# A change to a kernel

A Trainium2 kernel in raw Bass. Each change is traced through the code before it is run; then its result is given, and at the end why.

## The inputs

The reference program's inputs, by name, type and shape:

~~~text
x: float32 [6250, 256]
src: int32 [100000]
dst: int32 [100000]
L0_gnn_W: float32 [256, 256]
L0_gnn_bias: float32 [256]
L0_mix_Wqkv: float32 [256, 768]
L0_mix_Wproj: float32 [256, 256]
L0_mix_bproj: float32 [256]
L0_mix_ln_g: float32 [256]
L0_mix_ln_b: float32 [256]
L0_mix_Wg1: float32 [256, 64]
L0_mix_bg1: float32 [64]
L0_mix_Wg2: float32 [64, 256]
L0_mix_bg2: float32 [256]
L0_ffn_attention_mask: float32 [8, 1, 1, 512]
L0_ffn_wr: float32 [256, 1]
L0_ffn_br: float32 [1]
L0_ffn_w1: float32 [256, 1024]
L0_ffn_b1: float32 [1024]
L0_ffn_w2: float32 [1024, 256]
L0_ffn_b2: float32 [256]
~~~

## The kernel

This version passes the check below. Parts that the changes do not touch are left out, as marked.

~~~python
import itertools
import struct
from contextlib import ExitStack, contextmanager
import concourse.bass as bass
from concourse import mybir
F32 = mybir.dt.float32
BF16 = mybir.dt.bfloat16
F16 = mybir.dt.float16
I32 = mybir.dt.int32
ALU = mybir.AluOpType
ACT = mybir.ActivationFunctionType
AX = mybir.AxisListType
NODES, C, EDGES = 6250, 256, 100000
P = 125
NW = NODES // P
NPAIR = NW // 2
EP, EC = 125, EDGES // 125
GH = C // 4
HID = 4 * C
HC = HID // 128
KEEP = NODES // 2 - 1
EPS = 1e-5
TILE = 128
COLS = 1024
LOGF = 10
NB = 34
GROUP = 2
GEDGE = GROUP * TILE
ROUND = NB // GROUP
HOTS = 8
NOH = HOTS * GROUP
NBLK = (EDGES + GEDGE - 1) // GEDGE
NROUND = NBLK // ROUND
assert NROUND * ROUND == NBLK
LAG = 2
HCH = 200
NHIST = EC // HCH
RUN = 4
COLBITS, ROWBITS = 13, 7
NOROW, NOWIN, BASE = 127, 63, 0x20000000
EMPTY = struct.unpack("<f", struct.pack("<I", BASE | NOWIN << COLBITS + ROWBITS | NOROW << COLBITS))[0]
PART = 2 * C
NEWTON = 3
TOP = 15
NPARTS = 3
DIGIT = 3
LEVELS = (1 << DIGIT) - 1
LOW = 17
TOP_STEPS, LOW_STEPS = 5, 6
SEARCH = TOP_STEPS + LOW_STEPS
IDX_PARTS = ((0, 4), (4, 8), (8, 12), (12, ROUND))
NB_KT = 2
PEEK_FROM, PEEK, PEEK_LEAD = 7, 17, 12
KMAX_AT = PEEK * (NPAIR - 1 - PEEK_FROM) + 8
HELD = 16
HIST_AT = (6, 14)
KEYS_AT = 28
MAINS_FIRST = (8, 16)
LEADS = (4, 9, 16)
XCH = 10
NXL = NW // XCH
EARLY = 768
KT_BANK = (4, 5)
EARLY_LOG = 8
SPRAY = 112
SPILL = 4
def gps_layer(nc, x, src, dst, W, bias, Wqkv, Wproj, bproj, ln_g, ln_b, Wg1, bg1, Wg2, bg2,
              wr, br, w1, b1, w2, b2, out):
    table = nc.dram_tensor("table", (NODES, PART), F16, kind="Internal").ap()
    ctx = ExitStack()
    with ctx:
        def sb(name, shape, dt=F32):
            return ctx.enter_context(nc.sbuf_tensor(name, shape, dt))
        def sem(name):
            return ctx.enter_context(nc.semaphore(name))
        bank = [ctx.enter_context(nc.psum_tensor(f"bank{i}", [128, 512], F32)) for i in range(8)]
        big_t = sb("big_t", [128, NW, C])
        big_g = sb("big_g", [128, NW, C])
        xnT = big_t[:, :, 0:2 * P].rearrange("p w (c n) -> p w c n", c=2)
# ... lines 80 to 88 left out
        qkv = gath[:, NB - 6:NB, :].rearrange("p s c -> p (s c)").bitcast(F32).rearrange("p (c n) -> p c n", c=2)
# ... lines 90 to 107 left out
        ident = sb("ident", [128, 128])
# ... lines 109 to 113 left out
        zeros = zeros_b[:, :].bitcast(F32)
        W_in = sb("W_in", [128, 2, C])
# ... lines 116 to 120 left out
        WT = sb("WT", [128, 2, C])
        WqT = sb("WqT", [128, 2, C])
        Wqc = sb("Wqc", [128, 2, C])
# ... lines 124 to 142 left out
        rstd = sb("rstd", [P, NW])
        nmr = sb("nmr", [P, NW])
# ... lines 145 to 169 left out
        row_f = lnb_wide[0:1, :, :].rearrange("p a c -> p (a c)")
        ones_b = sb("ones_b", [65, 128], BF16)
        rows_b = sb("rows_b", [65, C], BF16)
        rows_h = sb("rows_h", [65, C], BF16)
        row_part = Wg1_in[0:1, :, :].rearrange("p a c -> p (a c)").bitcast(BF16)
        ek = xn
        vv_all = sb("vv", [128, 2, 2, 129])
        vv = vv_all[0:P, :, :, :]
        rden = sb("rden", [128, 2])
        ctxn = lnb_wide
        xt = h_s
        hself = parts[:, 0:2, :, :].rearrange("p j a c -> p j (a c)")
        ogT = W_in[:, 1, 0:2 * P].rearrange("p (c n) -> p c n", c=2)
        xb = W_in[0:P, 0, :]
        xm = keyA[0:P, 0 * C:1 * C]
        wz1 = sb("wz1", [P, 1])
        agg = WT[0:P, 0, :]
        low = WT[0:P, 1, :]
        x1 = keyA[0:P, 1 * C:2 * C]
        z = keyA[0:P, 2 * C:3 * C]
        zw = keyA[0:P, 3 * C:4 * C]
        zT = vv_all[:, :, :, :].rearrange("p a b n -> p (a b n)")[:, 0:2 * P].rearrange("p (c n) -> p c n", c=2)
        hid = keyB[:, 0:HC * P].rearrange("p (k n) -> p k n", k=HC)
        mv2 = sb("mv2", [P, 2])
        rs2 = sb("rs2", [P, 3])
        wz = sb("wz", [P, NW])
        spent = spent_all[0:P, :]
        sel_i = spent[:, 0:NW].bitcast(I32)
# ... lines 198 to 204 left out
        want = sb("want", [P, 2])
        tmp1 = nwt[:, 0, 0:LEVELS]
        above = nwt[:, 1, 0:LEVELS + 1]
        coef = spent[:, 10 * NW:11 * NW]
        names = ("edges wload wmain const const2 wtp wev hotr hist stats normd rowsh wss wsc diag nwt bn bna bg1 kps cntp chain sortd "
                 "keyp tabs final issued outs xn tp hid main hgv gtp ghT gps gate hev split xstore "
                 "moved kT kmaxd cntd kmt kmx kmr kv ekv ctxp ctxd ctxn wqcp wqcd oh arrived visits freed due duerow selfused "
                 "op og pp xb xm sum xh low x1 st nt zed zwt ztp zT hp gelu yp yv base csum").split()
        s = {n: sem("s_" + n) for n in names}
        s_slot = [sem(f"s_slot{j}") for j in range(NB)]
        s_hself = [sem(f"s_hself{j}") for j in range(2)]
        s_xt = [sem(f"s_xt{j}") for j in range(2)]
        s_tab = [sem(f"s_tab{j}") for j in range(NPARTS)]
        s_idx = [sem(f"s_idx{j}") for j in range(len(IDX_PARTS))]
        s_x = [sem(f"s_in{j}") for j in range(NXL)]
        def tab_landed(m, n):
            return 32 * len(range(n, m, NPARTS))
# ... lines 222 to 225 left out
        def turned_x(m, ahead=1):
            n = ahead * 2 * P
            if m < HELD:
                flat = held[m // 8][:, m % 8 * 2 * P:m % 8 * 2 * P + n]
                return flat.rearrange("p (w c n) -> p w c n", w=ahead, c=2)
            return xnT[:, m:m + ahead, :, :]
        x_v = x.rearrange("(p w) c -> p w c", w=NW)
        out_v = out.rearrange("(p w) c -> p w c", w=NW)
        tab_v = table.rearrange("(p w) c -> p w c", w=NW)
        OUTW = 5
        row_parts = ((0, SPRAY), (SPRAY, P))
        def at_head(eng, first, end):
            return nc.Fori(first, end, engines=(eng.engine,), head_slot={eng.engine: 0})
        @contextmanager
        def counted(eng, name, first, end):
            count = eng.alloc_register(name)
            eng.reg_mov(count, first)
            nc.br(name + "_loop", engines=(eng.engine,))
            with nc.body(name + "_loop", valid_engines=(eng.engine,)):
                q = eng.snap(count, min_val=0, max_val=NBLK - 1)
                eng.reg_add(count, count, 1)
                yield q, count
                eng.br_lt(count, end, on_true=name + "_loop", on_false=name + "_end")
            nc.switch_bb(name + "_end")
        @block.sync
        def _(sp):
            halves = ((0, SPRAY), (SPRAY, P))
            for lo, hi in halves:
                sp.dma_start(e_int[lo:hi, :], src_v[lo:hi, :]).then_inc(s["edges"], 16)
            for lo, hi in halves:
                sp.dma_start(col_of[lo:hi, 0:EC], dst_v[lo:hi, :]).then_inc(s["edges"], 16)
            for q in range(NXL):
                for lo, hi in halves:
                    sp.dma_start(big_g[lo:hi, q * XCH:(q + 1) * XCH, :],
                                 x_v[lo:hi, q * XCH:(q + 1) * XCH, :]).then_inc(s_x[q], 16)
            late = [
                (proj[:, :, :], Wproj.rearrange("(c p) n -> p c n", p=128)),
# ... lines 263 to 267 left out
            for to, of in late:
                sp.dma_start(to, of).then_inc(s["wload"], 16)
            with nc.allow_non_contiguous_dma(reason="a short vector onto partitions"):
                sp.dma_start(b1_sb[:, :], b1.rearrange("(c p) -> p c", p=128)).then_inc(s["wload"], 16)
            sp.wait_ge(s["hist"], NHIST + 1)
            sp.wait_ge(s["xstore"], HELD)
            for n in range(2):
                sp.dma_start(big_t[:, n * 8:(n + 1) * 8, 0:2 * P],
                             held[n][:, 0:8 * 2 * P].rearrange("p (w c) -> p w c", w=8)).then_inc(s["moved"], 16)
            sp.wait_ge(s["moved"], 32)
            sp.wait_ge(s["kT"], HELD // 2)
            sp.dma_start(w1_sb[:, :, :], w1.rearrange("(c p) n -> p c n", p=128)).then_inc(s["wload"], 16)
            sp.dma_start(w2_sb[:, :, :], w2.rearrange("(c p) n -> p c n", p=128)).then_inc(s["wload"], 16)
            sp.wait_ge(s["due"], 1)
            sp.wait_ge(s["gate"], NW)
            sp.dma_start(due_row[0:1, :].rearrange("a (i k) -> a i k", k=ROUND), visits_due[0:NROUND, :]).then_inc(s["duerow"], 16)
            for m in range(NW):
                n = m % NPARTS
                sp.wait_ge(s["split"], m + 1)
                for lo, hi in row_parts:
                    sp.dma_start(tab_v[lo:hi, m, :], parts[lo:hi, n, :, :].rearrange("p a c -> p (a c)")).then_inc(s_tab[n], 16)
            sp.wait_ge(s["tabs"], 2)
            sp.sem_inc(s["freed"], ROUND - LAG)
            sp.wait_ge(s["duerow"], 16)
            def indices(i, part):
                lo, hi = IDX_PARTS[part]
                sp.dma_start(idx_stage[:, lo * GROUP:hi * GROUP],
                             col_of[:, bass.ds(i * NB + lo * GROUP, (hi - lo) * GROUP)]).then_inc(s_idx[part], 16)
            def landed(i, k):
                for j in range(k * GROUP, (k + 1) * GROUP):
                    sp.wait_ge(s_slot[j], i * 16 + 16)
                sp.sem_inc(s["arrived"], 1)
                due = sp.value_load(due_row[0:1, bass.ds(i * ROUND + k, 1)], min_val=1, max_val=NBLK + NW + HOTS)
                sp.wait_ge(s["visits"], due)
                sp.sem_inc(s["freed"], 1)
            for part in range(len(IDX_PARTS)):
# ... lines 304 to 311 left out
            for g in range(NW // OUTW):
                sp.wait_ge(s["final"], (g + 1) * OUTW)
                sp.dma_start(out_v[0:SPRAY, g * OUTW:(g + 1) * OUTW, :],
                             big_g[0:SPRAY, g * OUTW:(g + 1) * OUTW, :]).then_inc(s["outs"], 16)
            sp.wait_ge(s["outs"], 2 * 16 * (NW // OUTW))
        @block.gpsimd
        def _(g):
            g.iota(iota_i[:, :], pattern=[[1, 128]], base=0, channel_multiplier=0).then_inc(s["const"], 1)
            g.iota(part_i[:, :], pattern=[[0, 1]], base=0, channel_multiplier=1).then_inc(s["const"], 1)
            g.memset(ident[:, :], 0.0).then_inc(s["const"], 1)
            g.memset(ones[:, :], 1.0).then_inc(s["const"], 1)
            g.memset(zeros[:, :], 0.0).then_inc(s["const"], 1)
            g.memset(vv_all[:, :, :, 128:129], 1.0).then_inc(s["const"], 1)
            g.wait_ge(s["const"], 6)
            g.affine_select(out=ident[:, :], in_=ident[:, :], compare_op=ALU.not_equal, fill=1.0, base=0,
                            pattern=[[-1, 128]], channel_multiplier=1).then_inc(s["const2"], 1)
            g.affine_select(out=lower[:, :], in_=ones[:, 0:128], compare_op=ALU.is_gt, fill=0.0, base=0,
                            pattern=[[1, 128]], channel_multiplier=-1).then_inc(s["const2"], 1)
            g.affine_select(out=heads[:, :], in_=ones[:, 0:128], compare_op=ALU.is_ge, fill=0.0, base=0,
                            pattern=[[-32, 4], [0, 32]], channel_multiplier=1).then_inc(s["const2"], 1)
            g.wait_ge(s["const2"], 3)
            g.affine_select(out=heads[:, :], in_=heads[:, :], compare_op=ALU.is_ge, fill=0.0, base=31,
                            pattern=[[32, 4], [0, 32]], channel_multiplier=-1).then_inc(s["const2"], 1)
            g.tensor_copy(ident_b[:, :], ident[:, :]).then_inc(s["const2"], 1)
            g.wait_ge(s["const2"], 5)
            g.wait_ge(s["wsc"], 1)
            for o in range(2):
                g.tensor_scalar(diag[:, o, :], ident[:, :], wun[:, o:o + 1], None, ALU.mult).then_inc(s["diag"], 1)
                g.tensor_scalar(diag[:, 2 + o, :], ident[:, :], b_col[:, o:o + 1], None, ALU.mult).then_inc(s["diag"], 1)
            for m in range(NW):
                j, n = m % 2, m % NPARTS
# ... lines 343 to 346 left out
            g.wait_ge(s["tabs"], 2)
            with at_head(nc.gpsimd, 0, NROUND) as i:
                for part, (lo, hi) in enumerate(IDX_PARTS):
                    g.wait_ge(s_idx[part], i * 16 + 16)
                    for k in range(lo, hi):
                        if k == ROUND - 6 // GROUP:
                            g.wait_ge(s["ctxd"], 1)
                        g.wait_ge(s["freed"], i * ROUND + (k + 1))
                        g.sem_inc(s["issued"], 1)
                        for j in range(k * GROUP, (k + 1) * GROUP):
                            g.indirect_dma_start(
                                out=gath[:, j, :], out_offset=None, in_=table[:, :],
                                in_offset=bass.IndirectOffsetOnAxis(ap=idx_stage[:, j:j + 1],
                                                                    axis=0)).then_inc(s_slot[j], 16)
        @block.scalar
        def _(a):
# ... lines 363 to 373 left out
            with nc.allow_non_contiguous_dma(reason="two short vectors onto partitions"):
                a.dma_start(lng[:, :], ln_g.rearrange("(c p) -> p c", p=128)).then_inc(s["wmain"], 16)
                a.dma_start(lnb[:, :], ln_b.rearrange("(c p) -> p c", p=128)).then_inc(s["wmain"], 16)
                a.dma_start(b_col[:, :], bias.rearrange("(c p) -> p c", p=128)).then_inc(s["wmain"], 16)
                a.dma_start(bg1_t[:, :], bg1.rearrange("(p a) -> p a", a=1)).then_inc(s["wmain"], 16)
            def unused(of):
                return of[:, :, :].rearrange("p a c -> p (a c)").bitcast(BF16).rearrange("p (a c) -> p a c", a=SPILL)
            a.wait_ge(s["wmain"], 16 * 9)
            for o in range(2):
                a.activation(WT[:, o, :], W_in[:, o, :], ACT.Square, accum_out=wss[:, o:o + 1]).then_inc(s["wss"], 1)
            for w in range(NW):
                if w % XCH == 0:
# ... lines 386 to 397 left out
            for c in range(2):
                a.activation(Wg1_g[:, c, :], Wg1_in[:, c, :], ACT.Identity, scale=lng[:, c:c + 1]).then_inc(s["wev"], 1)
            a.wait_ge(s["wtp"], 1)
            a.activation(WT[:, :, :], bank[0][:, :].rearrange("p (c n) -> p c n", c=2), ACT.Copy).then_inc(s["wev"], 1)
            a.activation(WqT[:, :, :], bank[1][:, :].rearrange("p (c n) -> p c n", c=2), ACT.Copy).then_inc(s["wev"], 1)
            a.wait_ge(s["stats"], 1)
            def scaled(m):
                if m >= 2:
                    a.wait_ge(s["tp"], m - 1)
                a.activation(xn[:, m % 2, :], big_g[0:P, m, :], ACT.Identity, bias=nmr[:, m:m + 1],
                             scale=rstd[:, m:m + 1]).then_inc(s["xn"], 1)
            def stored(m):
                a.wait_ge(s["tp"], m + 1)
                if m == HELD:
                    a.wait_ge(s["hist"], NHIST + 1)
                a.activation(turned_x(m)[:, 0, :, :], bank[m % 2][:, 0:2 * P].rearrange("p (c n) -> p c n", c=2),
                             ACT.Copy).then_inc(s["xstore"], 1)
            def hidden_out(m):
                j = m % 2
                a.wait_ge(s["hid"], m + 1)
                a.activation(hg[:, j, :], bank[2][0:P, 0:GH], ACT.Identity,
                             scale=r2[:, m:m + 1]).then_inc(s["hgv"], 1)
            def activated(m):
                a.wait_ge(s["gtp"], m + 1)
                a.activation(hgT[0:GH, m % 2, :], bank[7][0:GH, 0:P], ACT.Gelu, bias=bg1_t[:, :]).then_inc(s["ghT"], 1)
            def gate_out(m):
                a.wait_ge(s["gps"], m + 1)
                a.activation(big_g[:, m, 0:2 * P], bank[6][:, 0:2 * P], ACT.Tanh, scale=0.5).then_inc(s["gate"], 1)
            scaled(0)
            scaled(1)
# ... lines 428 to 441 left out
            def h_out(m):
                j = m % 2
                n = m % NPARTS
                a.wait_ge(s["main"], m + 1)
                if m >= 2:
                    a.wait_ge(s["split"], m - 1)
                if m >= NPARTS:
                    a.wait_ge(s_tab[n], tab_landed(m, n))
                a.activation(h_s[:, j, :], bank[j][0:P, 0:C], ACT.Identity, scale=norm[:, m:m + 1])
                a.activation(parts[:, n, 0, :], bank[j][0:P, 0:C], ACT.Identity,
                             scale=norm[:, m:m + 1]).then_inc(s["hev"], 1)
            def exponents(m):
                j = m % 2
                a.wait_ge(s["kv"], m + 1)
                if m >= 2:
                    a.wait_ge(s["ctxp"], m - 1)
                a.activation(ek[:, j, :], bank[4 + j][0:P, 0:C], ACT.Exp).then_inc(s["ekv"], 1)
                a.activation(vv[:, j, :, 0:128], bank[4 + j][0:P, C:2 * C].rearrange("p (h n) -> p h n", h=2),
                             ACT.Copy).then_inc(s["ekv"], 1)
            a.wait_ge(s["normd"], 1)
            for n in range(0, MAINS_FIRST[0]):
                h_out(n)
            a.wait_ge(s["kmt"], 1)
            a.activation(row_f[:, :], bank[3][0:1, C:2 * C], ACT.Copy, scale=-1.0).then_inc(s["kmx"], 1)
            a.activation(table_of[:, :], zeros[0:P, 0:1], ACT.Exp)
            for n in range(*MAINS_FIRST):
                h_out(n)
            for m in range(NW):
                exponents(m)
                for n in range(MAINS_FIRST[1] + 2 * m, MAINS_FIRST[1] + 2 * m + 2):
                    if n < NW:
                        h_out(n)
            for n in range(NPARTS):
                a.wait_ge(s_tab[n], tab_landed(NW, n))
            def loads(m, j):
                a.wait_ge(s["selfused"], m + 1)
                a.dma_start(hself[:, j, :], tab_v[:, bass.ds(m, 1), :].rearrange("p a c -> p (a c)")).then_inc(s_hself[j], 16)
                a.wait_ge(s["xm"], m + 1)
                a.dma_start(xt[:, j, :], x_v[:, bass.ds(m, 1), :].rearrange("p a c -> p (a c)")).then_inc(s_xt[j], 16)
            def hidden(m):
                a.wait_ge(s["ztp"], m + 2)
                a.activation(zT[:, :, :], bank[4][:, 0:2 * P].rearrange("p (c n) -> p c n", c=2),
                             ACT.Copy).then_inc(s["zT"], 1)
                for k in range(HC):
                    if k % 4 == 0:
                        a.wait_ge(s["hp"], m * 2 + (k // 4 + 1))
                        a.wait_ge(s["yp"], m + 1)
                    a.activation(hid[:, k, :], bank[5 + k // 4][:, (k % 4) * P:(k % 4 + 1) * P], ACT.Gelu_apprx_tanh,
                                 bias=b1_sb[:, k:k + 1]).then_inc(s["gelu"], 1)
            def window(w, j, first=False, last=False):
                if not last:
                    loads(w + 1, 1 - j)
                a.wait_ge(s["sum"], w + 1)
                a.wait_ge(s["x1"], w + 1)
                a.activation(low[:, :], bank[0][0:P, C:2 * C], ACT.Identity, scale=norm[:, bass.ds(w, 1)]).then_inc(s["low"], 1)
                if not first:
                    hidden(w - 1)
# ... lines 499 to 512 left out
        def _(t):
# ... lines 514 to 517 left out
            def histogram(n):
                t.wait_ge(s["hotr"], n + 1)
                for u in range(HCH):
                    last = t.matmul(bank[3][:, 0:NW], hot_row[:, u // RUN, :, u % RUN], hot_win[:, u // RUN, :, u % RUN],
                                    start=False, stop=False, skip_group_check=True)
                last.then_inc(s["hist"], 1)
# ... lines 524 to 544 left out
            def turn(m):
                t.wait_ge(s["xn"], m + 1)
                if m >= 2:
                    t.wait_ge(s["xstore"], m - 1)
                for c in range(2):
                    last = t.transpose(bank[m % 2][:, c * P:(c + 1) * P], xn[:, m % 2, c * 128:(c + 1) * 128], ident[0:P, 0:P])
                last.then_inc(s["tp"], 1)
            def hidden(m):
                t.wait_ge(s["xstore"], m + 1)
                if m:
                    t.wait_ge(s["hgv"], m)
                for c in range(2):
                    last = t.matmul(bank[2][0:P, 0:GH], turned_x(m)[:, 0, c, :], Wg1_g[:, c, :],
                                    start=c == 0, stop=c == 1)
                last.then_inc(s["hid"], 1)
            def keys(i):
                if i >= NB_KT:
                    t.wait_ge(s["kmaxd"], i - NB_KT + 1)
                for half in range(2):
                    for c in range(2):
                        last = t.matmul(bank[KT_BANK[i % NB_KT]][:, half * 2 * P:(half + 1) * 2 * P].rearrange("p (w n) -> p w n", w=2),
                                        qkv[:, c, C + half * 128:C + (half + 1) * 128], turned_x(2 * i, 2)[:, :, c, :],
                                        start=c == 0, stop=c == 1)
                last.then_inc(s["kT"], 1)
            def turn_gate(m):
                t.wait_ge(s["hgv"], m + 1)
                if m:
                    t.wait_ge(s["ghT"], m)
                t.transpose(bank[7][0:GH, 0:P], hg[:, m % 2, :], ident[0:P, 0:P]).then_inc(s["gtp"], 1)
            def gate(m):
                t.wait_ge(s["ghT"], m + 1)
                if m:
                    t.wait_ge(s["gate"], m)
                for half in range(2):
                    last = t.matmul(bank[6][:, half * P:(half + 1) * P], Wg2_b[:, half * 128:(half + 1) * 128], hgT[:, m % 2, :],
                                    start=True, stop=True)
                last.then_inc(s["gps"], 1)
            turn(0)
            for m in range(NW):
                if m in HIST_AT:
                    histogram(2 + HIST_AT.index(m))
                if m == HIST_AT[1]:
                    t.matmul(bank[3][:, 0:NW], ident_b[:, :], zeros_b[:, 0:NW], start=False, stop=True,
                             skip_group_check=True).then_inc(s["hist"], 1)
                if m == HIST_AT[1] + 2:
                    t.wait_ge(s["nwt"], 1)
                    t.matmul(bank[3][:, 64:64 + NW], ones[0:P, 0:128], deg[:, :], start=True, stop=True).then_inc(s["cntp"], 1)
                if m + 1 < NW:
                    turn(m + 1)
# ... lines 594 to 602 left out
            def main(m):
                j = m % 2
                if m >= 2:
                    t.wait_ge(s["hev"], m - 1)
                for c in range(2):
                    t.matmul(bank[j][0:P, 0:C], xnT[:, m, c, :], WT[:, c, :], start=c == 0, stop=False)
                t.matmul(bank[j][0:P, 0:C], ones_b[:, 0:P], rows_h[:, :], start=False, stop=True).then_inc(s["main"], 1)
            def keys_values(m):
                j = m % 2
                if m >= 2:
                    t.wait_ge(s["ekv"], 2 * (m - 1))
                for c in range(2):
                    t.matmul(bank[4 + j][0:P, 0:C], xnT[:, m, c, :], qkv[:, c, C:2 * C], start=c == 0, stop=False)
                t.matmul(bank[4 + j][0:P, 0:C], ones_b[:, 0:P], rows_b[:, :], start=False, stop=True)
                for c in range(2):
                    last = t.matmul(bank[4 + j][0:P, C:2 * C], xnT[:, m, c, :], qkv[:, c, 2 * C:3 * C], start=c == 0, stop=c == 1)
                last.then_inc(s["kv"], 1)
            def contexts(m):
                j = m % 2
                t.wait_ge(s["ekv"], 2 * m + 2)
                for half in range(2):
                    last = t.matmul(bank[6 + half][:, 0:129], ek[:, j, half * 128:(half + 1) * 128], vv[:, j, half, :],
                                    start=False, stop=False, skip_group_check=True)
                last.then_inc(s["ctxp"], 1)
            t.wait_ge(s["xstore"], NW)
            t.wait_ge(s["moved"], 32)
            t.wait_ge(s["rowsh"], 1)
            for n in range(0, MAINS_FIRST[0]):
                main(n)
            t.wait_ge(s["kmaxd"], NPAIR + 1)
            for half in range(2):
                last = t.transpose(bank[3][0:1, C + half * 128:C + (half + 1) * 128], kmax[:, half:half + 1], ident[:, :])
            last.then_inc(s["kmt"], 1)
            t.wait_ge(s["gate"], NW)
            for half in range(2):
                t.matmul(bank[6 + half][:, 0:129], ident[:, :], zeros[:, 0:129], start=True, stop=False, skip_group_check=True)
            for n in range(*MAINS_FIRST):
                main(n)
            t.wait_ge(s["kmr"], 1)
            for m in range(NW):
                if m == KEYS_AT:
                    t.wait_ge(s["sortd"], 1)
                    for b in range(COLS // 128):
                        last = t.transpose(bank[2 + b // 4][:, (b % 4) * 128:(b % 4 + 1) * 128],
                                           sorted_keys[:, b * 128:(b + 1) * 128], ident[:, :])
                    last.then_inc(s["keyp"], 1)
                keys_values(m)
                if m:
                    contexts(m - 1)
                for n in range(MAINS_FIRST[1] + 2 * m, MAINS_FIRST[1] + 2 * m + 2):
                    if n < NW:
                        main(n)
            contexts(NW - 1)
            for half in range(2):
                last = t.matmul(bank[6 + half][:, 0:129], ident[:, :], zeros[:, 0:129], start=False, stop=True, skip_group_check=True)
            last.then_inc(s["ctxd"], 1)
            loops = itertools.count()
            def sums(w, j, nth):
                first = t.value_load(first_block[0:1, bass.ds(w, 1)], min_val=0, max_val=NBLK - 1)
                end = t.value_load(end_block[0:1, bass.ds(w, 1)], min_val=1, max_val=NBLK)
                t.wait_ge(s_hself[j], nth * 16 + 16)
                t.wait_ge(s["x1"], w + 1)
                t.matmul(bank[0][:, 0:PART], ident_b[0:P, :], hself[:, j, :],
                         start=True, stop=False, skip_group_check=True).then_inc(s["selfused"], 1)
                with counted(t, f"sums{next(loops)}", first, end) as (q, upto):
                    made = q + (w + 1)
                    for value in (made, q % ROUND, made % HOTS):
                        t.compute_val(value)
                    t.wait_ge(s["arrived"], upto)
                    slots, hot_slots = bass.ds(q % ROUND, 1), bass.ds(made % HOTS, 1)
                    for u in range(GROUP):
                        last = t.matmul(bank[0][:, 0:PART],
                                        onehot_g[:, hot_slots, u * 128:(u + 1) * 128].rearrange("p a r -> p (a r)"),
                                        gath_g[:, slots, u * PART:(u + 1) * PART].rearrange("p a c -> p (a c)"),
                                        start=False, stop=False, skip_group_check=True)
                        if u == 0:
                            last.wait_op(s["oh"], t.lower_val(made), "sem-ge")
                    last.then_inc(s["visits"], 1)
                t.matmul(bank[0][:, 0:8], ident_b[:, :], zeros_b[:, 0:8],
                         start=False, stop=True, skip_group_check=True).then_inc(s["sum"], 1)
            def attention(m):
                t.wait_ge(s["og"], m + 1)
                for half in range(2):
                    for c in range(2):
                        last = t.matmul(bank[1][:, half * P:(half + 1) * P], Wqc[:, c, half * 128:(half + 1) * 128],
                                        xnT[:, bass.ds(m, 1), c, :].rearrange("p a n -> p (a n)"), start=c == 0, stop=c == 1)
                last.then_inc(s["op"], 1)
            def project(m):
                t.wait_ge(s["og"], m + 2)
                t.wait_ge(s["xm"], m + 2)
                for c in range(2):
                    last = t.matmul(bank[3][0:P, 0:C], ogT[:, c, :], proj[:, c, :], start=c == 0, stop=c == 1)
                last.then_inc(s["pp"], 1)
            def turn_z(m):
                t.wait_ge(s["zed"], m + 1)
                t.wait_ge(s["zT"], m + 1)
                for c in range(2):
                    last = t.transpose(bank[4][:, c * P:(c + 1) * P], z[:, c * 128:(c + 1) * 128], ident[0:P, 0:P])
                last.then_inc(s["ztp"], 1)
            def up(m):
                t.wait_ge(s["zT"], m + 2)
                t.wait_ge(s["gelu"], m * HC + 1)
                for k in range(HC):
                    for c in range(2):
                        last = t.matmul(bank[5 + k // 4][:, (k % 4) * P:(k % 4 + 1) * P],
                                        w1_sb[:, c, k * 128:(k + 1) * 128], zT[:, c, :], start=c == 0, stop=c == 1)
                    if k % 4 == 3:
                        last.then_inc(s["hp"], 1)
            def down(m):
                t.wait_ge(s["yv"], m + 1)
                for k in range(HC):
                    if k % 4 == 0:
                        t.wait_ge(s["gelu"], m * HC + (k + 5))
                    last = t.matmul(bank[7][0:P, 0:C], hid[:, k, :], w2_sb[:, k, :], start=k == 0, stop=k == HC - 1)
                last.then_inc(s["yp"], 1)
            def window(w, j, nth, first=False, last=False):
                if not first:
                    sums(w, j, nth)
                    turn_z(w - 1)
                if not last:
                    attention(w + 1)
                if not first:
                    up(w - 1)
                if not first:
                    down(w - 1)
                if not last:
                    project(w + 1)
# ... lines 730 to 757 left out
        def _(v):
            made = [0]
            def step(ins):
                made[0] += 1
                ins.then_inc(s["chain"], 1)
                v.wait_ge(s["chain"], made[0])
# ... lines 764 to 782 left out
            def histogram(n, between=None):
                if n:
                    v.wait_ge(s["hist"], n)
                wins, rows = (of[:, n * HCH:(n + 1) * HCH].rearrange("p (b j) -> p b j", j=RUN) for of in (win_b, row_b))
                for w in range(NW):
                    nc.vector.tensor_scalar(hot_win[:, :, w, :], wins, float(w), None, ALU.is_equal)
                for r in range(P):
                    if between and r == P // 2:
                        between()
                    last = nc.vector.tensor_scalar(hot_row[:, :, r, :], rows, float(r), None, ALU.is_equal)
                last.then_inc(s["hotr"], 1)
            def split_row(rows, made_of, ready):
                v.wait_ge(s[made_of], ready)
                for k in range(3):
                    step(nc.vector.tensor_copy(rows[32 * k:32 * k + 1, :], row_f[:, :]))
                    if k < 2:
                        step(nc.vector.tensor_copy(row_part[:, :], row_f[:, :]))
                        step(nc.vector.tensor_tensor(row_f[:, :], row_f[:, :], row_part[:, :], ALU.subtract))
            def inverse_sqrt(to, of, t):
                step(nc.vector.tensor_scalar(t.bitcast(I32), of.bitcast(I32), 1, None, ALU.logical_shift_right))
                step(nc.vector.tensor_scalar(to.bitcast(I32), t.bitcast(I32), -1.0, float(0x5F3759DF), ALU.mult, ALU.add))
                for _ in range(NEWTON):
                    step(nc.vector.tensor_tensor(t, to, to, ALU.mult))
                    step(nc.vector.tensor_tensor(t, t, of, ALU.mult))
                    step(nc.vector.tensor_scalar(t, t, -0.5, 1.5, ALU.mult, ALU.add))
                    step(nc.vector.tensor_tensor(to, to, t, ALU.mult))
# ... lines 809 to 843 left out
            def peek():
                n = peeks[0]
                v.wait_ge(s["kT"], n + 1)
                nc.vector.tensor_reduce(kpart[:, n, :], bank[KT_BANK[n % NB_KT]][:, 0:4 * P].rearrange("p (h n) -> p h n", h=2),
                                        AX.X, ALU.max).then_inc(s["kmaxd"], 1)
                peeks[0] += 1
# ... lines 850 to 866 left out
                        v.sem_inc(s["kmr"], 1)
            def distance(d):
                a, b = (k[:, :].rearrange("p (n two d) -> p n two d", two=2, d=d) for k in cur)
                exchange(a[:, :, 0, :], a[:, :, 1, :], b[:, :, 0, :], b[:, :, 1, :])
            def swap_blocks():
                step(nc.vector.transpose(cur[1][:, :], cur[0][:, :]))
                cur.reverse()
            def turn(m):
                step(nc.vector.tensor_scalar(cur[0][:, :], cur[0][:, :], sign[:, m:m + 1], None, ALU.mult))
            def local_stage(k, e, lo, hi, open_keys=True):
                size = 1 << k
                a, b = (q[:, lo:hi] for q in cur)
                if e == k - 1:
                    a, b = (q.rearrange("p (n s) -> p n s", s=size) for q in (a, b))
                    back = a[:, :, size - 1:size // 2 - 1:-1] if size > 2 else a[:, :, 1:2]
                    exchange(a[:, :, 0:size // 2], back, b[:, :, 0:size // 2], b[:, :, size // 2:size],
                             (hi - lo) // 256, open_keys)
                else:
                    a, b = (q.rearrange("p (n two d) -> p n two d", two=2, d=1 << e) for q in (a, b))
                    exchange(a[:, :, 0, :], a[:, :, 1, :], b[:, :, 0, :], b[:, :, 1, :], (hi - lo) // 256, open_keys)
# ... lines 887 to 889 left out
            def lead(lo, hi):
                for k, e in early[lo:hi]:
                    local_stage(k, e, 0, EARLY, open_keys=False)
# ... lines 893 to 927 left out
            nc.vector.tensor_copy(cnt[:, :], bank[3][:, 64:64 + NW]).then_inc(s["cntd"], 1)
# ... lines 929 to 993 left out
            def bounds_of(m):
                return (v.value_load(first_block[0:1, bass.ds(m, 1)], min_val=0, max_val=NBLK - 1),
                        v.value_load(end_block[0:1, bass.ds(m, 1)], min_val=1, max_val=NBLK))
            def hots(m, bounds):
                first, end = bounds
                row_base = minus_row[:, bass.ds(m, 1)]
                with counted(v, f"hots{next(loops)}", first, end) as (q, upto):
                    made = q + (m + 1)
                    for value in (made, made % HOTS, q * GROUP):
                        v.compute_val(value)
                    v.wait_ge(s["visits"], made)
                    slots = bass.ds(made % HOTS, 1)
                    for u in range(GROUP):
                        last = nc.vector.tensor_scalar(
                            onehot_g[:, slots, u * 128:(u + 1) * 128].rearrange("p a r -> p (a r)"),
                            iota_b[:, :], row_of[:, bass.ds(q * GROUP + u, 1)], row_base,
                            ALU.subtract, ALU.is_equal)
                    last.then_inc(s["oh"], 1)
            def base_of(m):
                return big_g[0:P, bass.ds(m, 1), :].rearrange("p a c -> p (a c)")
            def gated(m):
                v.wait_ge(s["op"], m + 2)
                v.wait_ge(s["pp"], m + 1)
                nc.vector.scalar_tensor_tensor(ogT[:, :, :], big_g[:, bass.ds(m, 1), 0:2 * P].rearrange("p a (c n) -> p (a c) n", c=2),
                                               1.0, bank[1][:, 0:2 * P].rearrange("p (c n) -> p c n", c=2),
                                               ALU.add, ALU.mult).then_inc(s["og"], 1)
            def mixed(m, j, nth):
                v.wait_ge(s_xt[j], nth * 16 + 16)
                nc.vector.tensor_tensor(xb[:, :], xt[:, j, :], bproj_bc[:, :], ALU.add).then_inc(s["xb"], 1)
                v.wait_ge(s["xb"], m + 1)
                v.wait_ge(s["pp"], m + 2)
                nc.vector.tensor_tensor(xm[:, :], bank[3][0:P, 0:C], xb[:, :], ALU.add).then_inc(s["xm"], 1)
# ... lines 1026 to 1064 left out
            def fed(m):
                v.wait_ge(s["yp"], m + 2)
                nc.vector.tensor_tensor(y_all[:, bass.ds(m, 1), :].rearrange("p a c -> p (a c)"), bank[7][0:P, 0:C],
                                        b2_bc[:, :], ALU.add).then_inc(s["yv"], 1)
            def window(w, j, nth, first=False, last=False):
                bounds = None if last else bounds_of(w + 1)
                normed(w)
                if not last:
                    gated(w + 1)
                    hots(w + 1, bounds)
                if not first:
                    fed(w - 1)
                if not last:
                    mixed(w + 1, 1 - j, nth)
            hots(0, bounds_of(0))
            v.wait_ge(s["wload"], 16 * 8)
            v.wait_ge(s["ctxd"], 1)
            for half in range(2):
                step(nc.vector.reciprocal(rden[:, half:half + 1], bank[6 + half][:, 128:129]))
            for half in range(2):
                last = nc.vector.scalar_tensor_tensor(ctxn[:, half, :], bank[6 + half][:, 0:128], rden[:, half:half + 1],
                                                      heads[:, :], ALU.mult, ALU.mult)
                if half == 0:
                    step(last)
            last.then_inc(s["ctxn"], 1)
            v.wait_ge(s["wqcp"], 1)
            nc.vector.tensor_scalar(Wqc[:, :, :], bank[4][:, :].rearrange("p (c n) -> p c n", c=2), 0.5, None,
                                    ALU.mult).then_inc(s["wqcd"], 1)
            gated(0)
            mixed(0, 0, 0)
# ... lines 1095 to 1149 left out
_INS = ["x", "src", "dst", "L0_gnn_W", "L0_gnn_bias", "L0_mix_Wqkv", "L0_mix_Wproj", "L0_mix_bproj", "L0_mix_ln_g",
        "L0_mix_ln_b", "L0_mix_Wg1", "L0_mix_bg1", "L0_mix_Wg2", "L0_mix_bg2", "L0_ffn_wr", "L0_ffn_br",
        "L0_ffn_w1", "L0_ffn_b1", "L0_ffn_w2", "L0_ffn_b2"]
def kernel(**inputs):
# ... lines 1154 to 1159 left out
    for name in _INS:
        a = _np.ascontiguousarray(inputs[name])
        arrays[f"in_{name}"] = a
        args.append(nc.dram_tensor(f"in_{name}", a.shape, _mybir.dt.from_np(a.dtype), kind="ExternalInput").ap())
    args.append(nc.dram_tensor("out_0", (NODES, C), _mybir.dt.float32, kind="ExternalOutput").ap())
# ... lines 1165 to 1168 left out
~~~

## The check

Each version is built for the chip and then run in the instruction-level simulator with its race detector on. The run must end, and the outputs must be finite and agree with the reference within bounds. A version can fail by a data race, a semaphore race, a deadlock, NaN or inf, wrong values, a read of memory that it has not written, or a refusal by the build. The simulator fills memory that was never written with NaN and refuses most reads of bytes that still belong to an earlier tile. The race detector takes semaphore waits and drains, with what follows from them, as order. Queue order serves between TensorE's matmuls and transposes, except in the row-tile case below; on another engine it does not order a compute instruction's write after an earlier compute instruction's read, whatever the distance. It also counts as data races, when nothing orders them, two engines on one PSUM bank and 32-partition quadrant, reads included; two matmuls from different row tiles of one tiling mode into one bank and quadrant; and two Pool instructions in which different Q7 cores both read or both write the same 16 partitions, the cores being counted from each operand's start partition. A wait on an engine's compute instruction covers its earlier compute instructions. Most reads of SBUF or PSUM bytes last written under another tensor's name are refused, padding included.

## Change 1, to the kernel above

~~~diff
--- before.py
+++ after.py
@@ -54,7 +54,7 @@
 KMAX_AT = PEEK * (NPAIR - 1 - PEEK_FROM) + 8
 HELD = 16
 HIST_AT = (6, 14)
-KEYS_AT = 28
+KEYS_AT = 35
 MAINS_FIRST = (8, 16)
 LEADS = (4, 9, 16)
 XCH = 10
@@ -173,8 +173,11 @@
         rows_h = sb("rows_h", [65, C], BF16)
         row_part = Wg1_in[0:1, :, :].rearrange("p a c -> p (a c)").bitcast(BF16)
         ek = xn
-        vv_all = sb("vv", [128, 2, 2, 129])
-        vv = vv_all[0:P, :, :, :]
+        vv_all = sb("vv", [128, 2, C + 2])
+        x_n = vv_all[0:P, :, :]
+        x_raw = W_in[0:P, :, :]
+        key_sums = Wqc
+        key_sums_t = W_in
         rden = sb("rden", [128, 2])
         ctxn = lnb_wide
         xt = h_s
@@ -188,7 +191,7 @@
         x1 = keyA[0:P, 1 * C:2 * C]
         z = keyA[0:P, 2 * C:3 * C]
         zw = keyA[0:P, 3 * C:4 * C]
-        zT = vv_all[:, :, :, :].rearrange("p a b n -> p (a b n)")[:, 0:2 * P].rearrange("p (c n) -> p c n", c=2)
+        zT = vv_all[:, :, :].rearrange("p a n -> p (a n)")[:, 0:2 * P].rearrange("p (c n) -> p c n", c=2)
         hid = keyB[:, 0:HC * P].rearrange("p (k n) -> p k n", k=HC)
         mv2 = sb("mv2", [P, 2])
         rs2 = sb("rs2", [P, 3])
@@ -208,10 +211,11 @@
         coef = spent[:, 10 * NW:11 * NW]
         names = ("edges wload wmain const const2 wtp wev hotr hist stats normd rowsh wss wsc diag nwt bn bna bg1 kps cntp chain sortd "
                  "keyp tabs final issued outs xn tp hid main hgv gtp ghT gps gate hev split xstore "
-                 "moved kT kmaxd cntd kmt kmx kmr kv ekv ctxp ctxd ctxn wqcp wqcd oh arrived visits freed due duerow selfused "
+                 "moved kT kmaxd cntd kmt kmx kmr kv ekv xnr ctxp sumcp sumtp sumtc vdone ctxn wqcp wqcd oh arrived visits freed due duerow selfused "
                  "op og pp xb xm sum xh low x1 st nt zed zwt ztp zT hp gelu yp yv base csum").split()
         s = {n: sem("s_" + n) for n in names}
         s_slot = [sem(f"s_slot{j}") for j in range(NB)]
+        s_xr = [sem(f"s_xr{j}") for j in range(2)]
         s_hself = [sem(f"s_hself{j}") for j in range(2)]
         s_xt = [sem(f"s_xt{j}") for j in range(2)]
         s_tab = [sem(f"s_tab{j}") for j in range(NPARTS)]
@@ -281,11 +285,25 @@
             sp.wait_ge(s["due"], 1)
             sp.wait_ge(s["gate"], NW)
             sp.dma_start(due_row[0:1, :].rearrange("a (i k) -> a i k", k=ROUND), visits_due[0:NROUND, :]).then_inc(s["duerow"], 16)
-            for m in range(NW):
+            def table_rows(m):
                 n = m % NPARTS
                 sp.wait_ge(s["split"], m + 1)
                 for lo, hi in row_parts:
                     sp.dma_start(tab_v[lo:hi, m, :], parts[lo:hi, n, :, :].rearrange("p a c -> p (a c)")).then_inc(s_tab[n], 16)
+            def x_rows(m):
+                if m >= 2:
+                    sp.wait_ge(s["xnr"], m - 1)
+                sp.dma_start(x_raw[:, m % 2, :], x_v[:, m, :]).then_inc(s_xr[m % 2], 16)
+            x_rows(0)
+            x_rows(1)
+            for n in range(MAINS_FIRST[1]):
+                table_rows(n)
+            for m in range(NW):
+                for n in range(MAINS_FIRST[1] + 2 * m, MAINS_FIRST[1] + 2 * m + 2):
+                    if n < NW:
+                        table_rows(n)
+                if m + 2 < NW:
+                    x_rows(m + 2)
             sp.wait_ge(s["tabs"], 2)
             sp.sem_inc(s["freed"], ROUND - LAG)
             sp.wait_ge(s["duerow"], 16)
@@ -321,7 +339,7 @@
             g.memset(ident[:, :], 0.0).then_inc(s["const"], 1)
             g.memset(ones[:, :], 1.0).then_inc(s["const"], 1)
             g.memset(zeros[:, :], 0.0).then_inc(s["const"], 1)
-            g.memset(vv_all[:, :, :, 128:129], 1.0).then_inc(s["const"], 1)
+            g.memset(vv_all[:, :, C:C + 1], 1.0).then_inc(s["const"], 1)
             g.wait_ge(s["const"], 6)
             g.affine_select(out=ident[:, :], in_=ident[:, :], compare_op=ALU.not_equal, fill=1.0, base=0,
                             pattern=[[-1, 128]], channel_multiplier=1).then_inc(s["const2"], 1)
@@ -350,7 +368,7 @@
                     g.wait_ge(s_idx[part], i * 16 + 16)
                     for k in range(lo, hi):
                         if k == ROUND - 6 // GROUP:
-                            g.wait_ge(s["ctxd"], 1)
+                            g.wait_ge(s["vdone"], 1)
                         g.wait_ge(s["freed"], i * ROUND + (k + 1))
                         g.sem_inc(s["issued"], 1)
                         for j in range(k * GROUP, (k + 1) * GROUP):
@@ -452,12 +470,13 @@
                              scale=norm[:, m:m + 1]).then_inc(s["hev"], 1)
             def exponents(m):
                 j = m % 2
-                a.wait_ge(s["kv"], m + 1)
+                a.wait_ge(s_xr[j], m // 2 * 16 + 16)
                 if m >= 2:
                     a.wait_ge(s["ctxp"], m - 1)
+                a.activation(x_n[:, j, 0:C], x_raw[:, j, :], ACT.Identity, bias=nmr[:, m:m + 1],
+                             scale=rstd[:, m:m + 1]).then_inc(s["xnr"], 1)
+                a.wait_ge(s["kv"], m + 1)
                 a.activation(ek[:, j, :], bank[4 + j][0:P, 0:C], ACT.Exp).then_inc(s["ekv"], 1)
-                a.activation(vv[:, j, :, 0:128], bank[4 + j][0:P, C:2 * C].rearrange("p (h n) -> p h n", h=2),
-                             ACT.Copy).then_inc(s["ekv"], 1)
             a.wait_ge(s["normd"], 1)
             for n in range(0, MAINS_FIRST[0]):
                 h_out(n)
@@ -471,6 +490,11 @@
                 for n in range(MAINS_FIRST[1] + 2 * m, MAINS_FIRST[1] + 2 * m + 2):
                     if n < NW:
                         h_out(n)
+            a.wait_ge(s["ctxp"], NW)
+            for half in range(2):
+                a.activation(key_sums[:, half, :], bank[6 + half][:, 0:C], ACT.Copy).then_inc(s["sumcp"], 1)
+            a.wait_ge(s["sumtp"], 1)
+            a.activation(key_sums_t[:, :, :], bank[4][:, :].rearrange("p (c n) -> p c n", c=2), ACT.Copy).then_inc(s["sumtc"], 1)
             for n in range(NPARTS):
                 a.wait_ge(s_tab[n], tab_landed(NW, n))
             def loads(m, j):
@@ -607,22 +631,20 @@
                 for c in range(2):
                     t.matmul(bank[j][0:P, 0:C], xnT[:, m, c, :], WT[:, c, :], start=c == 0, stop=False)
                 t.matmul(bank[j][0:P, 0:C], ones_b[:, 0:P], rows_h[:, :], start=False, stop=True).then_inc(s["main"], 1)
-            def keys_values(m):
+            def keys_of(m):
                 j = m % 2
                 if m >= 2:
-                    t.wait_ge(s["ekv"], 2 * (m - 1))
+                    t.wait_ge(s["ekv"], m - 1)
                 for c in range(2):
                     t.matmul(bank[4 + j][0:P, 0:C], xnT[:, m, c, :], qkv[:, c, C:2 * C], start=c == 0, stop=False)
-                t.matmul(bank[4 + j][0:P, 0:C], ones_b[:, 0:P], rows_b[:, :], start=False, stop=True)
-                for c in range(2):
-                    last = t.matmul(bank[4 + j][0:P, C:2 * C], xnT[:, m, c, :], qkv[:, c, 2 * C:3 * C], start=c == 0, stop=c == 1)
-                last.then_inc(s["kv"], 1)
+                t.matmul(bank[4 + j][0:P, 0:C], ones_b[:, 0:P], rows_b[:, :], start=False, stop=True).then_inc(s["kv"], 1)
             def contexts(m):
                 j = m % 2
-                t.wait_ge(s["ekv"], 2 * m + 2)
+                t.wait_ge(s["xnr"], m + 1)
+                t.wait_ge(s["ekv"], m + 1)
                 for half in range(2):
-                    last = t.matmul(bank[6 + half][:, 0:129], ek[:, j, half * 128:(half + 1) * 128], vv[:, j, half, :],
-                                    start=False, stop=False, skip_group_check=True)
+                    last = t.matmul(bank[6 + half][:, 0:C + 1], ek[:, j, half * 128:(half + 1) * 128], x_n[:, j, 0:C + 1],
+                                    start=m == 0, stop=m == NW - 1, skip_group_check=True)
                 last.then_inc(s["ctxp"], 1)
             t.wait_ge(s["xstore"], NW)
             t.wait_ge(s["moved"], 32)
@@ -634,8 +656,6 @@
                 last = t.transpose(bank[3][0:1, C + half * 128:C + (half + 1) * 128], kmax[:, half:half + 1], ident[:, :])
             last.then_inc(s["kmt"], 1)
             t.wait_ge(s["gate"], NW)
-            for half in range(2):
-                t.matmul(bank[6 + half][:, 0:129], ident[:, :], zeros[:, 0:129], start=True, stop=False, skip_group_check=True)
             for n in range(*MAINS_FIRST):
                 main(n)
             t.wait_ge(s["kmr"], 1)
@@ -646,16 +666,25 @@
                         last = t.transpose(bank[2 + b // 4][:, (b % 4) * 128:(b % 4 + 1) * 128],
                                            sorted_keys[:, b * 128:(b + 1) * 128], ident[:, :])
                     last.then_inc(s["keyp"], 1)
-                keys_values(m)
+                keys_of(m)
                 if m:
                     contexts(m - 1)
                 for n in range(MAINS_FIRST[1] + 2 * m, MAINS_FIRST[1] + 2 * m + 2):
                     if n < NW:
                         main(n)
             contexts(NW - 1)
+            t.wait_ge(s["sumcp"], 2)
+            for c in range(2):
+                for half in range(2):
+                    last = t.transpose(bank[4][:, c * C + half * 128:c * C + (half + 1) * 128],
+                                       key_sums[:, half, c * 128:(c + 1) * 128], ident[:, :])
+            last.then_inc(s["sumtp"], 1)
+            t.wait_ge(s["sumtc"], 1)
             for half in range(2):
-                last = t.matmul(bank[6 + half][:, 0:129], ident[:, :], zeros[:, 0:129], start=False, stop=True, skip_group_check=True)
-            last.then_inc(s["ctxd"], 1)
+                for c in range(2):
+                    last = t.matmul(bank[5][:, half * 128:(half + 1) * 128], key_sums_t[:, c, half * 128:(half + 1) * 128],
+                                    qkv[:, c, 2 * C + half * 128:2 * C + (half + 1) * 128], start=c == 0, stop=c == 1)
+            last.then_inc(s["vdone"], 1)
             loops = itertools.count()
             def sums(w, j, nth):
                 first = t.value_load(first_block[0:1, bass.ds(w, 1)], min_val=0, max_val=NBLK - 1)
@@ -1078,11 +1107,11 @@
                     mixed(w + 1, 1 - j, nth)
             hots(0, bounds_of(0))
             v.wait_ge(s["wload"], 16 * 8)
-            v.wait_ge(s["ctxd"], 1)
+            v.wait_ge(s["vdone"], 1)
             for half in range(2):
-                step(nc.vector.reciprocal(rden[:, half:half + 1], bank[6 + half][:, 128:129]))
+                step(nc.vector.reciprocal(rden[:, half:half + 1], bank[6 + half][:, C:C + 1]))
             for half in range(2):
-                last = nc.vector.scalar_tensor_tensor(ctxn[:, half, :], bank[6 + half][:, 0:128], rden[:, half:half + 1],
+                last = nc.vector.scalar_tensor_tensor(ctxn[:, half, :], bank[5][:, half * 128:(half + 1) * 128], rden[:, half:half + 1],
                                                       heads[:, :], ALU.mult, ALU.mult)
                 if half == 0:
                     step(last)
~~~

### Trace

1. The diff, in order.
- `KEYS_AT` goes from 28 to 35: the PE trip that turns `sorted_keys` into banks 2 and 3.
- `vv_all` goes from [128,2,2,129] to [128,2,258]. New views are `x_n` (on `vv_all`), `x_raw` and `key_sums_t` (on `W_in`) and `key_sums` (on `Wqc`). `zT` is re-viewed.
- Semaphores: `ctxd` leaves; `xnr`, `sumcp`, `sumtp`, `sumtc`, `vdone` and `s_xr[2]` come.
- SP: the table stores become `table_rows`, interleaved with `x_rows`, which loads x again.
- Pool: the ones memset moves to column C, and the late gather wait becomes `vdone`.
- ACT: `exponents` normalizes x into `x_n` and no longer evacuates V; two evacuations are added after the loop.
- PE: `keys_of` makes keys only; `contexts` accumulates 257 columns in banks 6 and 7; the seed and closing matmuls leave; four transposes (bank 4) and four matmuls (bank 5) come.
- DVE: it waits for `vdone`, and reads column C of banks 6 and 7 and all of the product in bank 5.

2. `KEYS_AT`. Could trip 35 close a cycle that trip 28 did not? `main(n)` runs for n = 16+2m and 17+2m, so n = 49 is issued at m = 16. Every main precedes both placements. The printed work after trip 28 consists of `keys_of` and `contexts`, which need ACT and SP. SP's wait in that stretch is `xnr`, and ACT's are `s_xr`, `ctxp` and `kv`. None of these names the sorted keys. Some of DVE's sort is left out. No cycle appears in the printed lines.

3. `vv_all`. 2*258 = 516 floats, as was 2*2*129, so space is unchanged. The memset `vv_all[:, :, C:C + 1]` fills column 256 for both j. ACT writes `x_n[:, j, 0:C]`, and PE reads `0:C + 1`. Column 257 is never read. `const` still counts six. Pool waits for 6 before the ident selects, so PE work that follows `const2` is ordered behind the memset. `zT` takes flat floats 0 to 249, and its first writer is ACT's `hidden`, after `ztp`, long after the contexts finish. No unwritten byte is read.

4. `x_raw` on `W_in`. Do the DMAs `x_rows(0)` and `x_rows(1)` overwrite W while it is being read? SP first passes `wait_ge(s["due"], 1)` and `wait_ge(s["gate"], NW)`. The gate activation follows ACT's `Square` reads of `W_in` and its wait for `wtp`, and it waits for `gps` = 50, which covers PE up to `gate(49)`. The printed `W_in` reader is the `Square`; PE lines 524 to 544 and 594 to 602 are left out. `due` covers DVE up to that increment. The printed lines order the overwrite.

5. `s_xr`. m=0 waits for 16 on `s_xr[0]`, m=1 for 16 on `s_xr[1]`, m=2 for 32 on `s_xr[0]`, and m=49 for 24*16+16 = 400 on `s_xr[1]`. `x_rows(2)` is issued after `xnr` >= 1, which means `exponents(0)` has finished its read and had already waited for 16. Two DMAs on one semaphore are therefore never in flight together. The Trainium skill's DMA page warns that two in-flight DMAs sharing a semaphore can satisfy a wait early; the `xnr` wait excludes that. The same wait covers the overwrite of `x_raw`.

6. Deadlock among SP, ACT and PE.
- SP trip m: table rows 16+2m and 17+2m, then `x_rows(m+2)` with a wait for `xnr` >= m+1.
- ACT trip m: `exponents(m)`, then `h_out(16+2m)` and `h_out(17+2m)`.
- First trip: x rows 0 and 1 are issued before any table row. `h_out(3)` needs table row 0, which follows them directly.
- m=10: `exponents(10)` needs `x_rows(10)`, issued in SP trip 8 after table rows 32 and 33. Those need `h_out(33)`, which ACT issues in trip 8. `h_out(36)` needs table row 33, already behind SP.
- PE trip 10: `keys_of(10)` needs `ekv` >= 9; `contexts(9)` needs `xnr` and `ekv` >= 10, from `exponents(9)`; `main(36)` needs `hev` >= 35, from `h_out(34)`, ACT trip 9.
- ACT `exponents(10)` needs `ctxp` >= 9, from `contexts(8)`, PE trip 9.
- Last: `x_rows(49)` is issued in SP trip 47 after `xnr` >= 48; table rows end at 49 in trip 16. `contexts(49)` follows the loop and needs counts of 50.

Every edge goes back in program order, so there is no cycle.

7. Buffer reuse in `exponents`. `x_n[:, j]` and `ek[:, j]` are rewritten at m after `ctxp` >= m-1, which is `contexts(m-2)`, the last reader of that j. `contexts(m)` waits for both `xnr` and `ekv` at m+1. `keys_of(m)` waits for `ekv` >= m-1, so the Exp of m-2 has left bank 4+j. One increment per trip replaces two, and both printed waits were rescaled.

8. Banks 6 and 7. Without the seeding matmul, does `start=m == 0` clear everything needed? The output is 128 partitions by 257 floats, 1028 bytes, in one bank. The PSUM page says the first matmul's flag clears bits over the whole bank in the quadrants written. Later trips use start=False, and the last has stop. No other printed PE instruction writes these banks between trips 0 and 49. The earlier users finish through `t.wait_ge(s["gate"], NW)`, since gate 49 implies the Gelu reads of bank 7. The two halves use different banks, so neither start harms the other.

9. The value product. `key_sums[:, half]` holds key features by x features. The transpose puts chunk c at `bank[4][:, c*C + half*128...]`: x features on partitions, keys in columns. The matmul `key_sums_t[:, c, half]` against `qkv[:, c, 2C+half*128...]`, summed over c, gives keys by values for that half. The old code formed ek.T @ (xn Wv), with no row added to V; this is (ek.T @ xn) Wv, equal by associativity. `x_n` uses the same `bias=nmr`, `scale=rstd` and node layout as `scaled`. Later writers of `rstd` and `nmr`, if any, would be in left-out lines. Column C still sums ek, the denominator.

10. Order in that tail. ACT reads banks 6 and 7 after `ctxp` = 50; PE waits for `sumcp` = 2, which also follows every Exp read of banks 4 and 5. ACT writes `key_sums_t` over `W_in` after `sumtp`. Its own earlier reads of `x_raw` need an order, since queue order does not serve. PE raised `sumtp` after waiting for `xnr` = 50, and that supplies it. PE reads `key_sums_t` after `sumtc`, and by then bank 4 is free. In bank 5 the start of half 1 clears bits, not data, and half 0 is already complete.

11. Consumers. DVE waits for `vdone`, then reads banks 5, 6 and 7; ACT's reads of 6 and 7 ended before it. The `scalar_tensor_tensor` has one PSUM tensor, and `heads` is in SBUF, so it is legal. `ogT` and `xb` on `W_in`, and `Wqc` by DVE, are written after `vdone`, which covers PE's reads of both. `up(0)` rewrites bank 5 only after the chain `zed`, `ztp`, `zT`, and the forward order of DVE puts `zed` after these reads. Bank 4's next use, for `wqcp`, is left out, but `sumtc` has already cleared ACT from it. Pool gathers over `qkv`'s last six slots only after `vdone`, past the last `qkv` read.

12. Weighing. No fault was found. The riskiest new access is the load of x into `W_in`, closed by `sp.wait_ge(s["gate"], NW)` at the start and by the `xnr` wait later. Left-out users of `W_in`, `Wqc`, `rstd` or `ekv` are the residual risk. The forecast is a pass.

Verdict before the run: it passes the check (chance of passing: 83 in 100).

### Result

The version passed the check. It also gave the right result on a Trainium2 chip.

## Why change 1 passed

A near version failed with a data race:

~~~text
PsumBankConflict: PSUM bank conflict (core 0): Activation READ(bank6) and the earlier PE WRITE(bank6) both use PSUM bank 6, partitions 0-31, and nothing orders them: the earlier instruction is PE instruction #1676 and engine Activation is only synchronized with PE instructions through #1673.
Prior Instruction I-5044 :  PE Matmult wait:S[s_ekv]>=50 out=[dt.float32@bank6_set:[[512, 128], [1, 257]]] in=[dt.float32@vv_set+258:[[516, 125], [1, 257]], dt.float32@xn_set+256:[[512, 125], [1, 128]]] start_tensor_calc=False stop_tensor_calc=True tile_size=(128, 128) tile_position=(0, 0) 
[cut]
~~~

From that version to this one:

~~~diff
--- before.py
+++ after.py
@@ -212,5 +212,5 @@
         names = ("edges wload wmain const const2 wtp wev hotr hist stats normd rowsh wss wsc diag nwt bn bna bg1 kps cntp chain sortd "
                  "keyp tabs final issued outs xn tp hid main hgv gtp ghT gps gate hev split xstore "
-                 "moved kT kmaxd cntd kmt kmx kmr kv ekv xnr ctxp ctxd sumcp sumtp sumtc vdone ctxn wqcp wqcd oh arrived visits freed due duerow selfused "
+                 "moved kT kmaxd cntd kmt kmx kmr kv ekv xnr ctxp sumcp sumtp sumtc vdone ctxn wqcp wqcd oh arrived visits freed due duerow selfused "
                  "op og pp xb xm sum xh low x1 st nt zed zwt ztp zT hp gelu yp yv base csum").split()
         s = {n: sem("s_" + n) for n in names}
@@ -491,5 +491,5 @@
                     if n < NW:
                         h_out(n)
-            a.wait_ge(s["ctxd"], 1)
+            a.wait_ge(s["ctxp"], NW)
             for half in range(2):
                 a.activation(key_sums[:, half, :], bank[6 + half][:, 0:C], ACT.Copy).then_inc(s["sumcp"], 1)
@@ -674,5 +674,4 @@
                         main(n)
             contexts(NW - 1)
-            t.sem_inc(s["ctxd"], 1)
             t.wait_ge(s["sumcp"], 2)
             for c in range(2):
~~~

The place where it could most easily have broken is ACT's evacuation of banks 6 and 7 right after PE's last accumulation. `contexts(NW - 1)` writes both banks and attaches its increment to the matmul itself: `last.then_inc(s["ctxp"], 1)`. ACT then runs `a.wait_ge(s["ctxp"], NW)` before `key_sums[:, half, :]` is copied from `bank[6 + half]`. With 50 contexts, a count of 50 means that the last one has completed, bank 6's matmul before it included.

The near version put a bare `t.sem_inc(s["ctxd"], 1)` after `contexts(NW - 1)`, and ACT waited for `ctxd`. Its message names ACT's read of bank 6 and the PE Matmult that waits for `s_ekv` >= 50, with 257 columns and `stop_tensor_calc=True`: `contexts(49)`, half 0. PE instruction #1676 is that write, and ACT was synchronized only through #1673.

The rule comes from the PSUM page: a semaphore increment that the sequencer executes waits only for earlier instructions to be dispatched, not completed, so the increment belongs on the producing matmul. The message agrees. By that page the near version's race could also collide on a chip; not run there.

The trace in hindsight. The forecast was right. Step 10 decided it: ACT reads banks 6 and 7 "after `ctxp` = 50", and the increment sits on the matmul, though the step does not say why that matters. Step 12 ranked the x load into `W_in` as the riskiest access; the near version broke at the bank 6 evacuation instead. Steps 2, 4, 9 and 11 lean on left-out lines (the sort, other `W_in` readers, later writers of `rstd` and `nmr`, bank 4's next use). The pass settles those doubts for the check, and the chip gave the right result.

To carry over. When a change adds an engine's read of a PSUM bank after a matmul group, check that the awaited increment is attached to the group's last matmul or to a later PE matmul or transpose, and not to a separate sequencer increment issued after it with no covering wait or drain between.
